# A change to a kernel

A Trainium2 kernel in raw Bass. Each change is traced through the code before it is run; then its result is given, and at the end why.

## The inputs

From the reference program:

~~~python
kernel_name = 'mk_perceiver_d4_seqx_r2_40ef1f'
~~~

The reference program's inputs, by name, type and shape:

~~~text
x: float32 [8, 64, 512]
ctx_1024: float32 [8, 512, 512]
mask_BxSxS2_ff0: float32 [8, 64, 512]
L0_xattn_Wq: float32 [512, 512]
L0_xattn_bq: float32 [512]
L0_xattn_Wk: float32 [512, 512]
L0_xattn_bk: float32 [512]
L0_xattn_Wv: float32 [512, 512]
L0_xattn_bv: float32 [512]
L0_xattn_Wo: float32 [512, 512]
L0_xattn_bo: float32 [512]
L0_attn_w_qkv: float32 [1536, 512]
L0_attn_w_proj: float32 [512, 512]
L0_ffn_ln_scale: float32 [512]
L0_ffn_ln_bias: float32 [512]
L0_ffn_gate_w: float32 [8, 512]
L0_ffn_Wg: float32 [8, 512, 1024]
L0_ffn_Wu: float32 [8, 512, 1024]
L0_ffn_Wd: float32 [8, 1024, 512]
L0_ffn_sWg: float32 [512, 1024]
L0_ffn_sWu: float32 [512, 1024]
L0_ffn_sWd: float32 [1024, 512]
L1_xattn_Wq: float32 [512, 512]
L1_xattn_Wk: float32 [512, 512]
L1_xattn_Wv: float32 [512, 512]
L1_xattn_Wo: float32 [512, 512]
L1_xattn_pre_g: float32 [512]
L1_xattn_pre_b: float32 [512]
L1_xattn_ln_g: float32 [512]
L1_xattn_ln_b: float32 [512]
L1_attn_in_proj_W: float32 [4096, 512]
L1_attn_in_proj_b: float32 [4096]
L1_attn_conv_w: float32 [1024, 4]
L1_attn_conv_b: float32 [1024]
L1_attn_dyn_W: float32 [96, 1024]
L1_attn_dyn_b: float32 [96]
L1_attn_dt_c: float32 [32]
L1_attn_selB_W: float32 [64, 1024]
L1_attn_selC_W: float32 [64, 1024]
L1_attn_seldt_W: float32 [32, 1024]
L1_attn_beta_W: float32 [32, 1024]
L1_attn_beta_b: float32 [32]
L1_attn_rg_W: float32 [32, 1024]
L1_attn_rg_b: float32 [32]
L1_attn_ug_W: float32 [32, 1024]
L1_attn_ug_b: float32 [32]
L1_attn_Q_W: float32 [2048, 1024]
L1_attn_out_W: float32 [512, 1024]
L1_attn_D: float32 [1024]
L1_attn_rms_w: float32 [512]
L1_attn_gn_w: float32 [1024]
L1_attn_gn_b: float32 [1024]
L1_ffn_gate_W: float32 [512, 4]
L1_ffn_gate_b: float32 [4]
L1_ffn_W1: float32 [4, 512, 512]
L1_ffn_b1: float32 [4, 512]
L1_ffn_g1: float32 [4, 512]
L1_ffn_be1: float32 [4, 512]
L1_ffn_W2: float32 [4, 512, 512]
L1_ffn_b2: float32 [4, 512]
L1_ffn_g2: float32 [4, 512]
L1_ffn_be2: float32 [4, 512]
L2_xattn_Wq: float32 [512, 512]
L2_xattn_bq: float32 [512]
L2_xattn_Wk: float32 [512, 512]
L2_xattn_bk: float32 [512]
L2_xattn_Wv: float32 [512, 512]
L2_xattn_bv: float32 [512]
L2_attn_ln1_g: float32 [2, 512]
L2_attn_ln1_b: float32 [2, 512]
L2_attn_wq: float32 [2, 512, 512]
L2_attn_bq: float32 [2, 512]
L2_attn_wk: float32 [2, 512, 512]
L2_attn_bk: float32 [2, 512]
L2_attn_wv: float32 [2, 512, 512]
L2_attn_bv: float32 [2, 512]
L2_attn_wo: float32 [2, 512, 512]
L2_attn_bo: float32 [2, 512]
L2_attn_ln2_g: float32 [2, 512]
L2_attn_ln2_b: float32 [2, 512]
L2_attn_w1: float32 [2, 512, 2048]
L2_attn_b1: float32 [2, 2048]
L2_attn_w2: float32 [2, 2048, 512]
L2_attn_b2: float32 [2, 512]
L2_attn_lnf_g: float32 [512]
L2_attn_lnf_b: float32 [512]
L2_ffn_Wg: float32 [512, 8]
L2_ffn_W1: float32 [8, 512, 2048]
L2_ffn_W2: float32 [8, 2048, 512]
L3_xattn_Wq: float32 [512, 512]
L3_xattn_bq: float32 [512]
L3_xattn_Wk: float32 [512, 512]
L3_xattn_bk: float32 [512]
L3_xattn_Wv: float32 [512, 512]
L3_xattn_bv: float32 [512]
L3_xattn_Wo: float32 [512, 512]
L3_xattn_bo: float32 [512]
L3_attn_Wq: float32 [512, 512]
L3_attn_bq: float32 [512]
L3_attn_Wk: float32 [512, 512]
L3_attn_bk: float32 [512]
L3_attn_Wv: float32 [512, 512]
L3_attn_bv: float32 [512]
L3_attn_Wo: float32 [512, 512]
L3_attn_bo: float32 [512]
L3_attn_W1: float32 [512, 2048]
L3_attn_b1: float32 [2048]
L3_attn_W2: float32 [2048, 512]
L3_attn_b2: float32 [512]
L3_attn_g1: float32 [512]
L3_attn_beta1: float32 [512]
L3_attn_g2: float32 [512]
L3_attn_beta2: float32 [512]
L3_ffn_gate_w: float32 [32, 512]
L3_ffn_gate_b: float32 [32]
L3_ffn_w1: float32 [32, 513, 2048]
L3_ffn_w2: float32 [32, 2049, 512]
~~~

## The kernel

This version passes the check below. Parts that the changes do not touch are left out, as marked.

~~~python
from contextlib import ExitStack, contextmanager
import numpy as np
import concourse.bass as bass
from concourse import mybir
F32 = mybir.dt.float32
ACT = mybir.ActivationFunctionType
ALU = mybir.AluOpType
X = mybir.AxisListType.X
P = 128
B, S, D = 8, 64, 512
N = B * S
T = N // P
C = D // P
SK = 512
KC = SK // P
# ... lines 16 to 21 left out
    def up(self, n=1):
        self.made += n * Signal.times
        return self.sem, n
    def at(self, n):
        return self.sem, self.base + n
@contextmanager
def repeat(eng, n):
    with eng.Fori(0, n) as i:
        Signal.times = n
        yield i
        Signal.times = 1
class Chain:
    def __init__(self, eng, steps, i=0, per=0):
        self.eng, self.steps, self.i, self.per = eng, steps, i, per
        self.start = steps.made
        self.n = 0
    def __call__(self, ins):
        ins.then_inc(*self.steps.up())
        self.n += 1
        self.eng.wait_ge(self.steps.sem, self.start + self.n + (self.i * self.per if self.per else 0))
    def end(self):
        assert not self.per or self.n == self.per, (self.n, self.per)
# ... lines 44 to 66 left out
        self.ps = ctx.enter_context(nc.psum_tensor("banks", [P, 8, 512], F32))
# ... lines 68 to 210 left out
def linear_features(m, outs, kchunks=C, sent=None, ahead=None, beside=None, on_pool=None):
# ... lines 212 to 215 left out
    with m.block() as block:
        first = (sent.sem, sent.made) if sent else landed[0].at(16)
# ... lines 218 to 224 left out
        def _(pe):
            for n, (o, mm) in enumerate(work):
                _, _, buf, srcT, _, _ = outs[o]
                if mm == 0:
                    pe.wait_ge(*(landed[o].at(16) if o else first))
# ... lines 230 to 237 left out
        def take(eng, mine, signal):
            for n, (o, mm) in enumerate(work):
                if on_act[n] != mine:
                    continue
                dstT, _, _, _, bias, f = outs[o]
                eng.wait_ge(*product.at(n + 1))
                if mine:
                    eng.activation(dstT[:, mm, :], m.ps[:, n % 4, :], f,
                                   bias=0.0 if bias is None else bias[:, mm:mm + 1]).then_inc(*signal.up())
# ... lines 247 to 302 left out
class HalfNorm:
    def __init__(self, m, src, n, eps, scale=None, bias=None, vectors=None, again=None, once=None, banks=(4, 5),
# ... lines 305 to 307 left out
        self.scale, self.bias, self.banks = scale, bias, banks
# ... lines 309 to 329 left out
        for half in range(2):
# ... lines 331 to 362 left out
    def take(self, act, half):
# ... lines 364 to 366 left out
        for c in range(C):
# ... lines 368 to 374 left out
            act.activation(out, bank, ACT.Identity,
                           bias=0.0 if self.bias is None else self.bias[:, c:c + 1],
                           scale=1.0 if self.scale is None else self.scale[:, c:c + 1]).then_inc(*self.taken.up())
class HalfFeatures:
    def __init__(self, m, outs, norm, banks, share=False):
        self.m, self.outs, self.norm, self.banks = m, outs, norm, banks
        self.work = [(o, mm) for o in range(len(outs)) for mm in range(outs[o][1].shape[2] // P)]
        self.G = len(self.work)
        self.share = share
        self.product, self.taken_a, self.taken_v = m.sig("half_product"), m.sig("half_taken_act"), m.sig("half_taken_dve")
    def on_act(self, q):
        return not self.share or self.outs[self.work[q % self.G][0]][3] != ACT.Identity or q % 2 == 0
    def product_of(self, pe, q):
        m, R = self.m, len(self.banks)
        half, n = divmod(q, self.G)
# ... lines 390 to 393 left out
        if q >= R:
            mine = sum(self.on_act(i) == self.on_act(q - R) for i in range(q - R + 1))
# ... lines 396 to 402 left out
    def take(self, eng, q):
# ... lines 404 to 407 left out
        half, n = divmod(q, self.G)
        o, mm = self.work[n]
        dst, _, bias, f, _ = self.outs[o]
# ... lines 411 to 414 left out
        if mine:
            eng.activation(out, bank, f, bias=0.0 if bias is None else bias[:, mm:mm + 1]).then_inc(*self.taken_a.up())
        elif bias is None:
            eng.tensor_copy(out, bank).then_inc(*self.taken_v.up())
        else:
            eng.tensor_scalar(out, bank, bias[:, mm:mm + 1], None, ALU.add).then_inc(*self.taken_v.up())
def tokens_then_features(m, dst, srcT, w, kchunks, brow, add, there, norm, outs=None, also=None, ahead=None,
# ... lines 422 to 426 left out
    with m.block() as block:
# ... lines 428 to 435 left out
        def _(pe):
# ... lines 437 to 458 left out
            elif kchunks > C:
# ... lines 460 to 471 left out
            if feats:
                for q in range(EARLY, 2 * feats.G):
                    feats.product_of(pe, q)
        @block.scalar
        def _(act):
# ... lines 477 to 481 left out
            if feats:
                for q in range(EARLY, 2 * feats.G):
# ... lines 484 to 490 left out
        def _(dve):
            step = Chain(dve, step_s)
# ... lines 493 to 509 left out
            if feats:
                for q in range(2 * feats.G):
                    feats.take(dve, q)
def norm_then_features(m, norm, outs, ahead=None, on_pool=None):
    step_s = m.sig("norm_step")
    feats = HalfFeatures(m, outs, norm, (6, 7, 0, 1), share=True)
    with m.block() as block:
        send(block, ahead)
        @block.tensor
        def _(pe):
# ... lines 520 to 522 left out
            for q in range(2 * feats.G):
                feats.product_of(pe, q)
        @block.scalar
        def _(act):
            norm.take(act, 0)
            norm.take(act, 1)
            for q in range(2 * feats.G):
# ... lines 530 to 536 left out
        def _(dve):
            step = Chain(dve, step_s)
# ... lines 539 to 546 left out
            for q in range(2 * feats.G):
# ... lines 548 to 554 left out
def first_loads(m, wkb, wvb, ctxT, wk, wv):
    return [(m.sig("ctx_landed0"), (ctxT[:, 0], m.d["ctxT"][0])), (m.sig("xw_landed"), (wkb[:], wk), (wvb[:], wv))]
MIX = D // 2
def quarter(a, rows, cols):
    return a[:, 2 * rows:2 * rows + 2, MIX * cols:MIX * cols + MIX]
# ... lines 560 to 563 left out
        ins = pool.tensor_tensor(sums[:, i], a, b, op)
    step(ins)
def cross_attention(m, oT, qT, hd, scale, wkb, wvb, ctxT, kbias=None, vcol=None, mask=None, clip=None, knorm=None,
                    ahead=None, inside=None, on_pool=None, head=None):
    J = D // hd // 2
    G = P // hd
    R = 4
    RP = 2 * G
    TB = (7, 7) if G == 4 else (4, 5)
    UN = C + KC
    U = UN // J
# ... lines 575 to 577 left out
    projected, k_taken, v_taken, q_spread = s("kv_projected"), s("k_taken"), s("v_taken"), s("q_spread")
    scored, max_ready, exp_done, inverted, scaled = s("scored"), s("max_ready"), s("probs_exp"), s("sum_inverted"), s("probs_scaled")
    turned, turned_taken, attended, o_taken = s("probs_turned"), s("probs_turned_taken"), s("attended"), s("attended_taken")
    vstep, k_turned, kn_ready, kn_taken = s("xattn_step"), s("ctx_turned"), s("ctx_normed"), s("ctx_turned_taken")
    var_ready, rooted = s("ctx_var"), s("ctx_rstd")
    pre = mask is not None or clip is not None
    TBN = len(set(TB))
    few = 0 if not (mask is not None or knorm) else 2 if not knorm else C
    split = not knorm
# ... lines 587 to 592 stand in the diff
    here = 16 if head else 0
    with m.local(inside=inside, kT=[P, 2, C, SK], v=[P, 2, KC, D], qs=[P, 2, C, S],
                 pr=[P, R, SK], prT=[P, RP, KC, P], sc=[P, 2, SK if pre else 1], col=[P, 2, J, 4],
                 extra=[P, max(few, 1), SK if few else 1], extraT=[P, C if knorm else 1, SK if knorm else 1],
                 wsum=[P, 2, 5, 2, MIX if split else 1], csum=[P, 2, 3, 2, MIX if split else 1],
                 part=[P, 3, 2, MIX if split else 1], bsum=[P, 2]) as \
            (kT, v, qs, pr, prT, sc, col, extra, extraT, wsum, csum, part, bsum), \
            m.block() as block:
        ps = m.ps
        def ctx_at(par, b):
            return ctx_landed[par].at(8 * b + 8 * par + (0 if par else here))
        def target(kind, par, keys, cols):
            return quarter(v[:, par], keys, cols) if kind else quarter(kT[:, par], cols, keys)
# ... lines 606 to 611 stand in the diff
            with repeat(eng, B // 2 - 1) as i:
                step = Chain(eng, steps, i, per) if per else None
                body(2 * i, 0, False, step)
                body(2 * i + 1, 1, False, step)
                if per:
                    step.end()
            step = Chain(eng, steps) if per else None
            body(B - 2, 0, True, step)
            body(B - 1, 1, True, step)
        @block.sync
        def _(sp):
            if head:
                start_loads(sp, head_loads[:2])
            if knorm:
# ... lines 626 to 628 left out
            sp.dma_start(ctxT[:, 1], m.d["ctxT"][1]).then_inc(*ctx_landed[1].up(16))
            if head:
                sp.wait_ge(*feats.product.at(2 * feats.G))
            if knorm:
# ... lines 633 to 640 left out
            def body(b, par, last, _):
                if mask is not None and not (last and par == 1):
                    sp.wait_ge(*max_ready.at(J * b + 1))
                    load_mask(b + 1, 1 - par)
                if not last:
                    sp.wait_ge(*(multiplied.at(PROD * b + 1) if split else projected.at(UN * b + UN)))
                    sp.dma_start(ctxT[:, par], m.d["ctxT"][b + 2]).then_inc(*ctx_landed[par].up(16))
                    if knorm:
                        sp.wait_ge(*k_turned.at(C * b + 2 * C))
                        sp.dma_start(extra[:], m.d["ctx"][b + 2]).then_inc(*tok_landed.up(16))
            if split:
                sp.wait_ge(*projected.at(UN))
            run(sp, body)
        @block.gpsimd
        def _(pool):
            for signal, n in ((o_taken, 1), (turned_taken, TBN), *([(multiplied, 1), (joined, 4)] if split else [])):
# ... lines 657 to 659 left out
            def mix_context(b, par, step):
                pool.wait_ge(*ctx_at(par, b))
                c11, c12, c21, c22 = (quarter(ctxT[:, par], j, i) for i in range(2) for j in range(2))
# ... lines 663 to 666 left out
                pool.tensor_tensor(c12, c12, c22, ALU.subtract).then_inc(*mixed.up())
            def offsets(b, par, kind, step):
                n, done = 6 * b + 3 * kind, 4 + 8 * b + 4 * kind
                pool.wait_ge(*copied.at(n + 2))
                step(pool.tensor_tensor(part[:, 2], part[:, 2], part[:, 0], ALU.subtract))
                pool.wait_ge(*copied.at(n + 3))
                step(pool.tensor_tensor(part[:, 2], part[:, 2], part[:, 1], ALU.subtract))
# ... lines 674 to 684 stand in the diff
                step = Chain(pool, pstep)
                pool.wait_ge(*w_landed.at(2 * here))
                pool.tensor_tensor(bsum[:], kbias[:, 0:2], kbias[:, 2:4], ALU.add)
# ... lines 688 to 694 stand in the diff
                    pool.tensor_tensor(m.rstd[:], m.den[:], m.minus_half[:], ALU.pow).then_inc(*rooted.up())
            if head:
                on_pool_last(pool)
            if on_pool:
                on_pool(pool)
        @block.tensor
        def _(pe):
            def unit(b, par, u, first=False):
                if u == 0:
                    pe.wait_ge(*(ctx_landed[par].at(8 * b + 8 * par + (0 if par else here))))
                    if knorm:
                        pe.wait_ge(*kn_taken.at(C * b + C))
                if u < 2:
                    if not first:
                        pe.wait_ge(*v_taken.at(KC * b + u - 1))
                elif u < C + 2:
                    pe.wait_ge(*k_taken.at(C * b + u - 1))
                else:
                    pe.wait_ge(*v_taken.at(KC * b + u - C - 1))
                for k in range(C):
                    if u < C:
                        ins = pe.matmul(ps[:, u % 2, :], wkb[:, k, u * P:(u + 1) * P],
                                        (extraT if knorm else ctxT[:, par])[:, k, :], start=(k == 0), stop=(k == C - 1))
                    else:
                        r = u - C
                        ins = pe.matmul(ps[:, u % 2, :], ctxT[:, par, k, r * P:(r + 1) * P], wvb[:, k, :],
                                        start=(k == 0), stop=(k == C - 1))
                ins.then_inc(*projected.up())
            def quarter_product(b, par, n):
                kind, i = divmod(n, 7)
                w, c = (wvb if kind else wkb), ctxT[:, 1 - par]
# ... lines 726 to 738 left out
                else:
                    pe.wait_ge(*joined.at(8 * b + 4 * kind + (i + 3 if i < 2 else i)))
# ... lines 741 to 745 left out
                ins.then_inc(*multiplied.up())
            def turn_context(b, c, first=False):
                if c == 0:
                    pe.wait_ge(*kn_ready.at(b + 1))
                if not (first and c == 0):
                    pe.wait_ge(*kn_taken.at(C * b + c))
# ... lines 752 to 763 stand in the diff
            def scores(par, g):
                for r in range(G):
                    rows = slice(hd * r, hd * r + hd)
                    for half in range(2):
                        c = 2 * g + half
                        ins = pe.matmul(ps[S * half:S * half + S, 2 + r, :], qs[rows, par, c, :], kT[rows, par, c, :],
                                        start=True, stop=True)
                ins.then_inc(*scored.up())
            if head:
# ... lines 773 to 775 left out
                for q in range(2 * feats.G):
                    feats.product_of(pe, q)
                    if q >= feats.G:
                        turn_context(0, q - feats.G, True)
                pe.wait_ge(*feats.taken_a.at(feats.G))
                pe.wait_ge(*feats.taken_v.at(feats.G))
            elif knorm:
# ... lines 783 to 785 left out
            for u in range(UN):
                unit(0, 0, u, True)
                if u == C + 1:
                    await_scores(0, 0, True)
                    scores(0, 0)
                if knorm and u >= C:
# ... lines 792 to 801 stand in the diff
                    for k in range(KC):
                        for r in range(G):
                            rows = slice(hd * r, hd * r + hd)
                            ins = pe.matmul(ps[rows, 6, c * S:(c + 1) * S], v[:, par, k, c * P + hd * r:c * P + hd * r + hd],
                                            prT[:, G * g + r, k, S * half:S * half + S],
                                            start=(k == 0), stop=(k == KC - 1))
# ... lines 808 to 819 stand in the diff
                        ins = pe.transpose(ps[:, TB[j % 2], k * P:(k + 1) * P], pr[:, j % R, k * P:(k + 1) * P],
                                           m.ident[:])
                    ins.then_inc(*turned.up())
                    if j + 2 == G:
# ... lines 824 to 841 stand in the diff
        def _(act):
            def spread(b, par, first=False):
                if not first:
                    act.wait_ge(*scored.at(2 * b - 1))
                act.activation(qs[:, par, :, :], qT[:].rearrange("p c (b n) -> p b c n", b=B)[:, b, :, :], ACT.Copy)\
                   .then_inc(*q_spread.up())
            def take_k(b, par, u):
                act.wait_ge(*projected.at(UN * b + u + 1))
                act.activation(kT[:, par, u, :], ps[:, u % 2, :], ACT.Identity,
                               bias=0.0 if kbias is None else kbias[:, u:u + 1]).then_inc(*k_taken.up())
            def copy_quarters(b, par, n):
                kind, i = divmod(n, 7)
# ... lines 854 to 856 left out
                if i == 0:
                    act.wait_ge(*joined.at(8 * b + 4 * kind + 4))
                src, dst = halves(n % 2), part[:, (2, 0, 1)[i]]
                if kind:
                    act.activation(dst, src, ACT.Copy).then_inc(*copied.up())
                else:
                    for r in range(2):
                        bias = bsum[:, r:r + 1] if i == 0 else kbias[:, 2 * i - 2 + r:2 * i - 1 + r]
                        ins = act.activation(dst[:, r, :], src[:, r, :], ACT.Identity, bias=bias)
                    ins.then_inc(*copied.up())
            def take_context(b, c, first=False):
                act.wait_ge(*k_turned.at(C * b + c + 1))
                if c == 0 and not first:
                    act.wait_ge(*projected.at(UN * b - UN + C))
                act.activation(extraT[:, c, :], ps[:, 7, :], ACT.Identity, bias=knorm[1][:, c:c + 1],
                               scale=knorm[0][:, c:c + 1]).then_inc(*kn_taken.up())
            def power(b, par, j):
                act.wait_ge(*max_ready.at(J * b + j + 1))
                src = sc[:, j % 2, :] if pre else ps[:, 2 + j % G, :]
                act.activation(pr[:, j % R, :], src, ACT.Exp, bias=col[:, par, j, 1:2],
                               scale=1.0 if mask is not None else scale,
                               accum_out=col[:, par, j, 2:3]).then_inc(*exp_done.up())
            def divide(b, par, j):
                act.wait_ge(*inverted.at(J * b + j + 1))
                act.activation(pr[:, j % R, :], pr[:, j % R, :], ACT.Copy, scale=col[:, par, j, 3:4])\
                   .then_inc(*scaled.up())
            if head:
                norm.take(act, 0)
                norm.take(act, 1)
                for q in range(2 * feats.G):
                    feats.take(act, q)
                    if q >= feats.G:
                        take_context(0, q - feats.G, True)
                act.wait_ge(*feats.taken_v.at(feats.G))
            elif knorm:
                for c in range(C):
                    take_context(0, c, True)
            spread(0, 0, True)
            for u in range(C):
                take_k(0, 0, u)
# ... lines 897 to 905 stand in the diff
                end = last and par == 1
# ... lines 907 to 929 stand in the diff
            def norm_context(b, step):
                dve.wait_ge(*tok_landed.at(16 * b + 16))
                for k in range(KC):
                    ins = dve.bn_stats(m.stats[:, k, :], extra[:, k, :])
                step(ins)
                dve.memset(m.den[:], 0.0)
                for k in range(KC):
# ... lines 937 to 940 left out
                for k in range(KC):
# ... lines 942 to 944 left out
            def row_max(b, par, j, step, first=False):
                dve.wait_ge(*scored.at(2 * b + j // G + 1))
                src = ps[:, 2 + j % G, :]
                if pre and not first:
                    dve.wait_ge(*exp_done.at(J * b + j - 1))
                if mask is not None:
                    dve.wait_ge(*mask_landed[par].at(16 * b + 32 - 16 * par))
                    step(dve.scalar_tensor_tensor(sc[:, j % 2, :], src, scale, extra[:, par, :], ALU.mult, ALU.add))
                if clip is not None:
                    step(dve.tensor_scalar(sc[:, j % 2, :], src, -clip, clip, ALU.max, ALU.min))
                if pre:
                    src = sc[:, j % 2, :]
                step(dve.tensor_reduce(col[:, par, j, 0:1], src, X, ALU.max, negate=True))
                dve.tensor_scalar(col[:, par, j, 1:2], col[:, par, j, 0:1], 1.0 if mask is not None else scale, None,
                                  ALU.mult).then_inc(*max_ready.up())
            def invert(b, par, j):
                dve.wait_ge(*exp_done.at(J * b + j + 1))
                dve.reciprocal(col[:, par, j, 3:4], col[:, par, j, 2:3]).then_inc(*inverted.up())
            def take_v(b, par, r):
                dve.wait_ge(*projected.at(UN * b + C + r + 1))
                dve.tensor_copy(v[:, par, r, :], ps[:, r % 2, :]).then_inc(*v_taken.up())
            def join_quarters(b, par, n):
                kind, i = divmod(n, 7)
# ... lines 968 to 975 left out
                keys, cols = ((1, 0), (0, 1), (0, 0), (1, 1))[i - 3]
                dve.tensor_tensor(target(kind, 1 - par, keys, cols), halves(n % 2), part[:, which], ALU.add)\
                   .then_inc(*joined.up())
            if head:
                step = Chain(dve, head_step)
# ... lines 981 to 988 left out
            step = Chain(dve, vstep)
            if knorm:
                norm_context(0, step)
            if head:
                for q in range(2 * feats.G):
                    feats.take(dve, q)
            if knorm:
# ... lines 996 to 1004 stand in the diff
                end = last and par == 1
                for j in range(J):
# ... lines 1007 to 1029 stand in the diff
                if vcol is None:
                    ins = dve.tensor_copy(dst, src)
                else:
                    ins = dve.tensor_tensor(dst, src, vcol.unsqueeze(2).to_broadcast([P, C, S]), ALU.add)
                ins.then_inc(*o_taken.up())
            run(dve, body, 2 * ((2 if pre else 1) * J + (2 if knorm else 0)))
def attention(m, z, qT, kT, wv, wo, v_sent, out_sent, scale, vrow=None, orow=None, clip=None, bound=None, custom=False,
# ... lines 1037 to 1042 left out
    v_done, v_taken, v_ready = s("self_values"), s("self_values_taken"), s("self_value_extras")
    turned, turned_taken, attended, normed = s("self_turned"), s("self_turned_taken"), s("self_attended"), s("self_normed")
    o_turned, o_taken, product, added, step_s = s("self_o_turned"), s("self_o_taken"), s("self_product"), s("self_added"), s("self_step")
    with m.local(inside=inside, sc=[P, 2, H, S], prT=[P, 2, H2, P], v=[P, B, H2, W], o=[P, 2, D], oT=[P, 2, C, P], col=[P, T, 4, H],
                 vbias=[P, H2, hd], edge=[P, S], mix=[P, D]) as (sc, prT, v, o, oT, col, vbias, edge, mix), \
            m.block() as block:
        ps = m.ps
        send(block, ahead)
        if rope:
# ... lines 1052 to 1055 left out
            half_of = lambda n: (qT, kT)[n // C][:, n % C, :]
# ... lines 1057 to 1076 left out
        def _(pe):
            def scores(t):
                if t:
                    pe.wait_ge(*scores_taken.at(t))
                for c in range(R):
                    for side in range(2):
                        cols = slice(t * P + S * side, t * P + S * side + S)
                        for r in range(R):
                            rows = slice(hd * r, hd * r + hd)
                            ins = pe.matmul(ps[S * side:S * side + S, r, c * S:(c + 1) * S], qT[rows, c, cols], kT[rows, c, cols],
# ... lines 1087 to 1096 left out
            def turn_probs(t, g):
                if g == 0:
                    pe.wait_ge(*powered.at(t + 1))
                if t == 0 and g == 0:
                    pe.wait_ge(*v_taken.at(1))
# ... lines 1102 to 1107 left out
            def attend(t):
                pe.wait_ge(*turned_taken.at(2 * t + 2))
                if t:
                    pe.wait_ge(*normed.at(t))
                else:
                    pe.wait_ge(*v_taken.at(T))
                    if not custom:
                        pe.wait_ge(*v_ready.at(1))
                for i in range(H2):
                    for side in range(2):
                        for q in range(2):
                            keys = slice(64 * q, 64 * q + 64)
                            ins = pe.matmul(ps[S * side:S * side + S, 5 + q, W * i:W * i + W],
                                            prT[keys, t % 2, i, S * side:S * side + S], v[keys, 2 * t + side, i, :],
                                            start=True, stop=True)
                if custom:
                    for side in range(2):
                        for q in range(2):
                            keys = slice(64 * q, 64 * q + 64)
                            ins = pe.matmul(ps[S * side:S * side + S, 5 + q, 256:512], m.ones[keys, 0:S],
                                            v[keys, 2 * t + side, :, :].rearrange("p i n -> p (i n)"), start=True, stop=True)
                ins.then_inc(*attended.up())
            def turn_output(t):
                if t == 0:
                    run_idle(m, pe, OUT[t], 12 if custom else 8)
                elif t == 1:
                    pe.wait_ge(*scores_taken.at(T))
                elif t == 2:
# ... lines 1136 to 1171 left out
            attend(0)
            turn_probs(1, 0)
            scores(T - 1)
            for t in range(T - 1):
                turn_probs(t + 1, 1)
                turn_output(t)
                attend(t + 1)
# ... lines 1179 to 1185 left out
            if feats:
# ... lines 1187 to 1189 left out
                for q in range(6, 2 * feats.G):
                    feats.product_of(pe, q)
        @block.scalar
        def _(act):
# ... lines 1194 to 1196 left out
            def take_turned(t, g):
# ... lines 1198 to 1200 left out
                act.activation(prT[:, t % 2, R * g:R * g + R, :].rearrange("p g n -> p (g n)"), ps[:, 4, :], ACT.Copy)\
                   .then_inc(*turned_taken.up())
            def take_output(t):
# ... lines 1204 to 1206 left out
                act.activation(oT[:, t % 2, :, :].rearrange("p c n -> p (c n)"), ps[:, OUT[t], :], ACT.Copy).then_inc(*o_taken.up())
# ... lines 1208 to 1220 left out
            if feats:
# ... lines 1222 to 1225 left out
                for q in range(6, 2 * feats.G):
                    feats.take(act, q)
        @block.vector
        def _(dve):
            step = Chain(dve, step_s)
# ... lines 1231 to 1257 left out
            def take_values(t):
# ... lines 1259 to 1261 left out
                if vrow is None:
                    dve.tensor_copy(dst, src).then_inc(*v_taken.up())
                else:
                    if t == 0:
                        dve.wait_ge(*v_ready.at(2 if custom else 3))
                    dve.tensor_tensor(dst, src, vbias[:].unsqueeze(1).to_broadcast([P, 2, H2, hd]), ALU.add)\
                       .then_inc(*v_taken.up())
# ... lines 1269 to 1354 left out
def L0_xattn_and_attn(m):
# ... lines 1356 to 1359 left out
    with m.local(qT=[P, C, N], oT=[P, C, N], w=[P, C, D], bo=[P, D], b=[P, 3, C],
                 wkb=[P, C, D], wvb=[P, C, D], ctxT=[P, 2, C, SK], bound=[P, S], zero=[P, D]) as \
# ... lines 1362 to 1377 left out
        kT, wv = ctxT[:, 0], ctxT[:, 1]
# ... lines 1379 to 1384 left out
def L3_xattn(m, chunks, bo):
# ... lines 1386 to 1388 left out
    oT, w, qT, wkb, wvb = (slots(i, 1).rearrange("p (k n) -> p k n", k=C) for i in range(5))
    ctxT = slots(5, 2).rearrange("p (b k n) -> p b k n", b=2, k=C)
# ... lines 1391 to 1398 left out
def L0_ffn(m):
# ... lines 1400 to 1402 left out
    SLOTS = 2 * N // H + E - 1
# ... lines 1404 to 1443 left out
    with m.local(ring=[P, R, C * F], gw=[P, C, E], gws=[P, 2, C, E], ln=[P, 2, C], before=[P, E, E], place=[P, E]) as \
# ... lines 1445 to 1464 left out
        with m.local(hs=[P, FC, N], xt=[P, 2, D], xT=[P, 2, C, P], sg=[P, 2, HALF], h=[P, F], hT=[P, FC, P], o=[P, 2, D],
# ... lines 1466 to 1649 left out
            def _(act):
# ... lines 1651 to 1665 left out
                for p, group in enumerate(GROUPS):
# ... lines 1667 to 1677 left out
                    act.activation(o[:, p % 2, :], ps[:, 6, :], ACT.Copy).then_inc(*o_taken.up())
                    if p == OWN_AFTER:
                        act.wait_ge(*own_turned.at(1))
                        act.activation(hotsT[:], ps[:, 4, :], ACT.Copy).then_inc(*own_taken.up())
# ... lines 1682 to 1812 left out
def L1_xattn(m, big, rmsw, attn_loads):
# ... lines 1814 to 1816 left out
    with m.local(inside=big, qT=[P, C, N], oT=[P, C, N], w=[P, C, D], pre=[P, 2, C], ln=[P, 2, C], rows=[P, 2, D],
                 wkb=[P, C, D], wvb=[P, C, D], ctxT=[P, 2, C, SK]) as (qT, oT, w, pre, ln, rows, wkb, wvb, ctxT):
# ... lines 1819 to 1833 left out
        cross_attention(m, oT, qT, 64, 1.0 / temp, wkb, wvb, ctxT, clip=10000.0 * temp, inside=big[:, used:],
                        knorm=(pre[:, 0, :], pre[:, 1, :]), ahead=(out_sent, (w, d["L1_xattn_Wo"])), head=head)
        L1_xattn_output(m, oT, w, out_sent, ln, rows[:, 0, :], wvb, wkb, ctxT[:, 0], qT, rmsw, attn_loads)
def L1_xattn_output(m, oT, w, out_sent, ln, grow, rowsn, lnT, part, gelu, rmsw, attn_loads):
# ... lines 1838 to 1841 left out
    with m.block() as block:
        ps = m.ps
# ... lines 1844 to 1879 left out
        def _(act):
            def take(t):
                act.wait_ge(*turned.at(t + 1))
                for c in range(C):
                    ins = act.activation(lnT[:, c, t * P:(t + 1) * P], ps[:, 4 + t % 2, c * P:(c + 1) * P], ACT.Identity,
                                         bias=ln[:, 1, c:c + 1], scale=ln[:, 0, c:c + 1])
# ... lines 1886 to 1938 left out
def L1_ffn(m, ring, before, gbias, first_sent):
# ... lines 1940 to 1943 left out
    first, second, var_ready, rooted = s("e_first"), s("e_second"), s("e_var"), s("e_rstd")
# ... lines 1945 to 1948 left out
    with m.local(w1b=[P, C, D], w2=[P, 2, C, D], h=[P, 2, T, D], hT=[P, 2, C, N], b2=[P, E, D], g1=[P, E, C], be1=[P, E, C],
# ... lines 1950 to 1952 left out
        ps = m.ps
# ... lines 1954 to 1956 left out
        def _(sp):
# ... lines 1958 to 1965 left out
            for e in range(2):
                sp.wait_ge(*first.at(T * e + T))
# ... lines 1968 to 1982 left out
            def up(e):
                if e == 0:
                    pe.wait_ge(first_sent.sem, first_sent.made)
                else:
                    pe.wait_ge(*w1_landed[e % 2].at(16 if e < 3 else 32))
                if e == 1:
                    pe.wait_ge(*centred.at(1))
                if e >= 2:
                    pe.wait_ge(*combined.at(e - 1))
                products(e, m.yT, w1[e % 2], b1, first)
# ... lines 1993 to 2108 left out
def L2_xattn_and_attn(m, first, second, gw, gate_sent, disp, next_loads):
# ... lines 2110 to 2117 left out
    with m.local(b=[P, 2, C], bv=[P, D], ctx=[P, 2, 2, KC, D]) as (b, bv, ctx):
        q2T = disp[:].rearrange("p t e n -> p (t e n)").rearrange("p (c n) -> p c n", c=C)
        ctxT = first[:].rearrange("p (t b) c n -> p t b c n", t=2)
# ... lines 2121 to 2130 left out
        with m.local(pr=[P, 2, SK], prT=[P, 2, KC, P], o=[P, 2, D],
# ... lines 2132 to 2142 left out
            def _(pe):
# ... lines 2144 to 2166 left out
                def attend(t):
                    pe.wait_ge(*ctx_landed[t % 2].at(16 * (t // 2)))
                    pe.wait_ge(*taken.at(t + 1))
                    if t >= 2:
                        pe.wait_ge(*scaled.at(t - 1))
                    for k in range(KC):
                        for half in range(2):
                            ins = pe.matmul(ps[64 * half:64 * half + 64, 4 + t % 2, :],
                                            prT[:, t % 2, k, 64 * half:64 * half + 64], ctx[:, t % 2, half, k, :],
                                            start=(k == 0), stop=(k == KC - 1))
                    ins.then_inc(*attended.up())
# ... lines 2178 to 2201 left out
            def _(act):
# ... lines 2203 to 2208 left out
                def take_output(t):
                    act.wait_ge(*o_turned.at(t + 1))
                    act.activation(m.yT[:, :, t * P:(t + 1) * P], ps[:, 6, :].rearrange("p (c n) -> p c n", c=C),
                                   ACT.Copy).then_inc(*o_taken.up())
# ... lines 2213 to 2221 left out
            def _(dve):
                step = Chain(dve, step_s)
                def row_max(t):
                    dve.wait_ge(*scored.at(t + 1))
                    step(dve.tensor_reduce(col[:, t, 0:1], ps[:, t % 2, :], X, ALU.max, negate=True))
                    step(dve.tensor_tensor(col[:, t, 1:2], col[:, t, 0:1], qb[:, t:t + 1], ALU.subtract))
                    dve.tensor_scalar(col[:, t, 2:3], col[:, t, 1:2], qb[:, t:t + 1], scale, ALU.add, ALU.mult)\
                       .then_inc(*max_ready.up())
# ... lines 2230 to 2280 left out
        up = wa.rearrange("p (k n) -> p k n", k=C)
# ... lines 2282 to 2310 left out
        self.before = [s.made for s in self.landed]
# ... lines 2312 to 2354 left out
        ps = m.ps
# ... lines 2356 to 2418 left out
    with m.local(first=[P, 4, C, 512], second=[P, 3, C, 512], gw=[P, C, E], before=[P, E, E], earlier=[P, P], place=[P, E],
                 disp=[P, T, E, 64]) as (first, second, gw, before, earlier, place, disp):
# ... lines 2421 to 2426 left out
def L2_ffn(m, first, held, before, earlier, place, disp, w1_landed):
# ... lines 2428 to 2437 left out
    with m.local(xT=[P, C, E, SL], cmbT=[P, PAIRS, N], fourth=[P, C, 512], wb=[P, 2, 4, 4, D], hq=[P, 2, 512], hT=[P, 4, 512],
# ... lines 2439 to 2441 left out
        ps = m.ps
# ... lines 2443 to 2464 left out
            def up(p, g):
                n = 4 * p + g
                pe.wait_ge(*w1_landed[0][g].at(16 * p))
                pe.wait_ge(*w1_landed[1][g].at(16 * p + (0 if g < 3 else 16)))
                if n >= 2:
                    pe.wait_ge(*gelu_done.at(n - 1))
                for k in range(C):
                    for i in range(2):
                        ins = pe.matmul(ps[HALF * i:HALF * i + HALF, g % 2, :], xT[:, k, 2 * p + i, :], wa[i][g][:, k, :],
                                        start=(k == 0), stop=(k == C - 1))
                ins.then_inc(*up_done.up())
# ... lines 2476 to 2536 left out
        def _(act):
            act.wait_ge(*centred.at(1))
            act.activation(sc[:], sc[:], ACT.Exp).then_inc(*powered.up())
            for t in (1, 3):
                act.wait_ge(*gathered.at(t + 1))
                act.activation(xT[:, :, :, 16 * t:16 * t + 16], ps[:, t, :].rearrange("p (c e n) -> p c e n", c=C, e=E),
                               ACT.Copy).then_inc(*gather_act.up())
# ... lines 2544 to 2608 left out
def L3_ffn(m, chunks, vectors, gw, gb, b1c, b2c, fold):
# ... lines 2610 to 2623 left out
    with m.local(kept=[P, 2, S], mT=[P, C, E, B], keb=[P, groups + 1, S], b2r=[P, D], h=[P, FC, B4], mine=[P, 2, C, B4],
# ... lines 2625 to 2627 left out
        ps = m.ps
# ... lines 2629 to 2711 left out
        def _(act):
            act.wait_ge(*b2_turned.at(1))
            act.activation(b2r[:], ps[:, 7, :], ACT.Copy).then_inc(*b2_copied.up())
# ... lines 2715 to 2721 left out
            act.activation(both[:, 1, :], ps[:, 3, :], ACT.Copy).then_inc(*merged_a.up())
            act.wait_ge(*mine_ready.at(1))
            act.activation(mT[:].rearrange("p c e (t h) -> p h c t e", h=2)[:, 1],
                           ps[:, 3, :].rearrange("p (c t e) -> p c t e", c=C, t=T), ACT.Copy).then_inc(*m_taken_a.up())
            act.wait_ge(*zeroed.at(1))
            for e in range(E):
                act.wait_ge(*up_done(e))
                act.activation(hq, ps[:, 0, :], ACT.Copy).then_inc(*h_copied.up())
# ... lines 2730 to 2741 left out
                act.activation(part, ps[:, 2, :], ACT.Copy).then_inc(*parts_copied.up())
# ... lines 2743 to 2859 left out
        self.bias = scratch[1][:, 1024:1024 + NS]
        self.dt_c = scratch[1][:, 1536:1536 + H]
        self.weights = scratch[2][:, 0:NC * NS].rearrange("p (c n) -> p c n", c=NC)
class Fillers:
    SLOTS = 4
# ... lines 2865 to 2869 left out
        self.before = [x.made for x in self.landed]
# ... lines 2871 to 2879 left out
    def load(self, sp):
        f = self.loaded
        self.loaded += 1
        if f >= self.SLOTS:
            last = f - self.SLOTS
            sp.wait_ge(self.done.sem, self.done0 + self.first_unit[last] + (2 if self.jobs[last][0] == "key" else 1))
# ... lines 2886 to 2896 left out
        job, ps, m = self.jobs[f], self.m.ps, self.m
# ... lines 2898 to 2909 left out
    def take(self, act, x):
# ... lines 2911 to 2913 left out
        if job[0] == "key":
            c = job[1]
            act.activation(self.pairs[:, 4 + i, c, :], bank, ACT.Identity,
                           bias=self.inb[:, 8 * (1 + i) + c:8 * (1 + i) + c + 1]).then_inc(*self.taken.up())
        else:
            act.activation(self.qv[:, job[2], job[1], :], bank, ACT.Copy).then_inc(*self.taken.up())
    def wait_taken(self, eng, x):
        eng.wait_ge(self.taken.sem, self.taken0 + x + 1)
def L1_values(m, qv, u, wv, vectors, small, sel, mean, vecs, convw, inb, fill):
# ... lines 2923 to 2927 left out
    with m.block() as block:
        ps = m.ps
# ... lines 2930 to 2966 left out
        def _(act):
            def activate(c):
                act.wait_ge(*convolved.at(c + 1))
                act.activation(u[:, c, :], u[:, c, :], ACT.Silu, bias=vecs[:, 0, c:c + 1]).then_inc(*activated.up())
            for n in range(NC):
                act.wait_ge(*product.at(n + 1))
                act.activation(v[:, n, :], ps[:, 4 + n % 4, :], ACT.Identity, bias=inb[:, n:n + 1]).then_inc(*taken.up())
# ... lines 2974 to 2990 left out
def L1_states(m, pairs, u, quantT, sel, tmp, small, fill):
# ... lines 2992 to 3006 left out
    with m.block() as block:
        ps = m.ps
# ... lines 3009 to 3056 left out
        def _(act):
# ... lines 3058 to 3060 left out
            act.activation(n3, n3, ACT.Ln, bias=1.0).then_inc(*to_dve.up())
# ... lines 3062 to 3175 left out
def L1_outputs(m, pairs, u, qv, quantT, sel, tmp, vecs, inb, mean, zw, fill, ow, out_sent, gw, gate_sent, loads,
# ... lines 3177 to 3183 left out
    left, last = fill.first_unit[8] + 14, len(fill.units)
# ... lines 3185 to 3189 left out
    with m.block() as block:
        ps = m.ps
        @block.sync
        def _(sp):
# ... lines 3194 to 3196 left out
            sp.wait_ge(fill.done.sem, fill.done0 + last)
            start_loads(sp, expert_loads)
        @block.tensor
        def _(pe):
# ... lines 3201 to 3207 left out
            def gates(n):
                if n == 0:
                    pe.wait_ge(z_sent.sem, z_sent.made)
                    fill.wait_taken(pe, last - 1)
# ... lines 3212 to 3465 left out
~~~

## The check

Each version is built for the chip and then run in the instruction-level simulator with its race detector on. The run must end, and the outputs must be finite and agree with the reference within bounds. A version can fail by a data race, a semaphore race, a deadlock, NaN or inf, wrong values, a read of memory that it has not written, or a refusal by the build. The simulator fills memory that was never written with NaN and refuses most reads of bytes that still belong to an earlier tile.

## Change 1, to the kernel above

~~~diff
--- before.py
+++ after.py
@@ -587,6 +587,10 @@
     PROD = 14
     wmixed, mixed, multiplied, copied = s("weights_mixed"), s("ctx_mixed"), s("quarters_product"), s("quarters_copied")
     offset, joined, pstep = s("quarters_offset"), s("quarters_joined"), s("mix_step")
+    end_keys, end_keys_taken = s("last_keys_product"), s("last_keys_taken")
+    end_values, end_values_taken = s("last_values_product"), s("last_values_taken")
+    KEYS_AT = (3, 3, 3, 3, 2, 2, 0, 0)
+    VALUES_AT = ((0,) * 6 + (1, 1), (1,) * 6 + (0, 0)) if J == 8 else ((0, 0, 2, 1), (2, 1, 1, 1))
     norm, outs, head_loads, on_pool_last = head or (None, None, None, None)
     feats = HalfFeatures(m, outs, norm, (6, 0, 1, 4), share=True) if head else None
     head_step = s("head_step")
@@ -606,6 +610,9 @@
         def quarters_of(j):
             first = 7 * (j // 4) + 2 * (j % 4)
             return range(first, first + (2 if j % 4 < 3 else 1))
+        def end_parts(side, j):
+            first = sum(VALUES_AT[0]) * side + sum(VALUES_AT[side][:j])
+            return range(first, first + VALUES_AT[side][j])
         def halves(bank):
             return ps[:, bank, :].rearrange("p (r n) -> p r n", r=2)
         def run(eng, body, per=0, steps=vstep):
@@ -674,11 +681,9 @@
                 for i in range(2):
                     pool.wait_ge(*joined.at(done + i + 1))
                     pool.tensor_tensor(part[:, i], target(kind, par, 1 - i, i), part[:, 2], ALU.add).then_inc(*offset.up())
-            def body(b, par, last, step):
-                if last and par == 1:
-                    return
+            def body(b, par, mixes, step):
                 offsets(b, 1 - par, 0, step)
-                if not last:
+                if mixes:
                     mix_context(b + 2, par, step)
                 offsets(b, 1 - par, 1, step)
             if split:
@@ -688,7 +693,14 @@
                 mix_weights(pool, step, wkb, wsum[:, 0])
                 mix_weights(pool, step, wvb, wsum[:, 1])
                 mix_context(1, 1, step)
-                run(pool, body, 10, pstep)
+                with repeat(pool, B // 2 - 2) as i:
+                    step = Chain(pool, pstep, i, 10)
+                    body(2 * i, 0, True, step)
+                    body(2 * i + 1, 1, True, step)
+                    step.end()
+                step = Chain(pool, pstep)
+                body(B - 4, 0, True, step)
+                body(B - 3, 1, False, step)
             if knorm:
                 with repeat(pool, B) as b:
                     pool.wait_ge(*var_ready.at(b + 1))
@@ -752,12 +764,14 @@
                 for k in range(KC):
                     ins = pe.transpose(ps[:, 7, k * P:(k + 1) * P], extra[:, k, c * P:(c + 1) * P], m.ident[:])
                 ins.then_inc(*k_turned.up())
-            def await_scores(b, g, first=False):
+            def await_scores(b, g, first=False, end=False):
                 if not first:
                     pe.wait_ge(*exp_done.at(J * b + G * g))
                 if g == 0:
                     pe.wait_ge(*q_spread.at(b + 1))
-                    if split and not first:
+                    if split and end:
+                        pe.wait_ge(*end_keys_taken.at(C))
+                    elif split and not first:
                         pe.wait_ge(*joined.at(8 * b))
                     else:
                         pe.wait_ge(*k_taken.at(C * b + C))
@@ -792,10 +806,33 @@
                     turn_context(1, u - C)
             if split:
                 pe.wait_ge(*v_taken.at(KC))
-            def attend(b, par, g):
+            def last_keys(n):
+                u, k = divmod(n, C)
+                if n == 0:
+                    pe.wait_ge(*ctx_at(1, B - 1))
+                if k == 0:
+                    pe.wait_ge(*(joined.at(8 * (B - 2) + 3 + u) if u < 2 else end_keys_taken.at(u - 1)))
+                ins = pe.matmul(ps[:, u % 2, :], wkb[:, k, u * P:(u + 1) * P], ctxT[:, 1, k, :],
+                                start=(k == 0), stop=(k == C - 1))
+                if k == C - 1:
+                    ins.then_inc(*end_keys.up())
+            def last_values(n):
+                half, r = divmod(n, KC)
+                if n >= 2:
+                    pe.wait_ge(*end_values_taken.at(n - 1))
+                else:
+                    pe.wait_ge(*(end_keys_taken.at(C - 1 + n) if split else k_taken.at(C * B - 1 + n)))
+                for k in range(C):
+                    ins = pe.matmul(ps[:, n % 2, 0:MIX], ctxT[:, 1, k, r * P:(r + 1) * P],
+                                    wvb[:, k, MIX * half:MIX * half + MIX], start=(k == 0), stop=(k == C - 1))
+                ins.then_inc(*end_values.up())
+            def attend(b, par, g, end=False):
                 pe.wait_ge(*turned_taken.at(TBN + J * b + G * g + G))
+                if end:
+                    pe.wait_ge(*end_values_taken.at(KC * g + KC))
+                elif g == 0:
+                    pe.wait_ge(*(joined.at(8 * b + 4) if split else v_taken.at(KC * b + KC)))
                 if g == 0:
-                    pe.wait_ge(*(joined.at(8 * b + 4) if split else v_taken.at(KC * b + KC)))
                     pe.wait_ge(*o_taken.at(b + 1))
                 for half in range(2):
                     c = 2 * g + half
@@ -808,12 +845,13 @@
                 ins.then_inc(*attended.up())
             def body(b, par, last, _):
                 end = last and par == 1
+                keys = 0
                 for j in range(J):
                     n = J * b + j
                     if j + 2 == G:
                         await_scores(b, 1)
                     elif j + 2 == J and not end:
-                        await_scores(b + 1, 0)
+                        await_scores(b + 1, 0, end=last)
                     pe.wait_ge(*scaled.at(n + 1))
                     pe.wait_ge(*turned_taken.at(n + 1))
                     for k in range(KC):
@@ -824,18 +862,28 @@
                         scores(par, 1)
                     elif j + 2 == J and not end:
                         scores(1 - par, 0)
-                    if not end and split:
+                    if last:
+                        if not end and split:
+                            for keys in range(keys, keys + KEYS_AT[j]):
+                                last_keys(keys)
+                            keys += KEYS_AT[j] > 0
+                        elif not end:
+                            for u in range(U * j, min(U * j + U, C)):
+                                unit(b + 1, 1 - par, u)
+                        for n in end_parts(par, j):
+                            last_values(n)
+                    elif split:
                         for n in quarters_of(j):
                             quarter_product(b, par, n)
-                    elif not end:
+                    else:
                         for u in range(U * j, U * j + U):
                             unit(b + 1, 1 - par, u)
-                            if knorm and not last and u >= C:
+                            if knorm and u >= C:
                                 turn_context(b + 2, u - C)
                     if j % G == G - 1:
-                        attend(b, par, j // G)
-                    if end and j + 1 < J:
-                        pe.wait_ge(*(joined.at(8 * B - 4) if split else v_taken.at(KC * B)))
+                        attend(b, par, j // G, end)
+                    if end and not VALUES_AT[1][j] and j + 1 < J:
+                        pe.wait_ge(*end_values_taken.at(2 * KC - 1))
                         run_idle(m, pe, 0, 6)
             run(pe, body)
         @block.scalar
@@ -897,9 +945,19 @@
             if knorm:
                 take_context(1, 0)
                 take_context(1, 1)
+            def take_last_keys(u):
+                act.wait_ge(*end_keys.at(u + 1))
+                act.activation(kT[:, 1, u, :], ps[:, u % 2, :], ACT.Identity,
+                               bias=0.0 if kbias is None else kbias[:, u:u + 1]).then_inc(*end_keys_taken.up())
+            def take_last_values(n):
+                half, r = divmod(n, KC)
+                act.wait_ge(*end_values.at(n + 1))
+                act.activation(v[:, 1, r, MIX * half:MIX * half + MIX], ps[:, n % 2, 0:MIX], ACT.Copy)\
+                   .then_inc(*end_values_taken.up())
             for j in range(2):
                 power(0, 0, j)
-                divide(0, 0, j)
+                if j == 0:
+                    divide(0, 0, 0)
                 if knorm:
                     take_context(1, 2 + j)
             def body(b, par, last, _):
@@ -907,23 +965,32 @@
                 for j in range(J):
                     if j == 0 and not end:
                         spread(b + 1, 1 - par)
+                    if j + 1 < J:
+                        divide(b, par, j + 1)
+                    elif not end:
+                        divide(b + 1, 1 - par, 0)
                     if j + 2 < J:
                         power(b, par, j + 2)
                     elif not end:
                         power(b + 1, 1 - par, j + 2 - J)
-                    if not end and split:
+                    if last:
+                        if not end and split:
+                            for u in range(sum(KEYS_AT[:j]) // C, sum(KEYS_AT[:j + 1]) // C):
+                                take_last_keys(u)
+                        elif not end:
+                            for u in range(U * j, min(U * j + U, C)):
+                                take_k(b + 1, 1 - par, u)
+                        for n in end_parts(par, j):
+                            take_last_values(n)
+                    elif split:
                         for n in quarters_of(j):
                             copy_quarters(b, par, n)
-                    elif not end:
+                    else:
                         for u in range(U * j, U * j + U):
                             if u < C:
                                 take_k(b + 1, 1 - par, u)
-                            elif knorm and not last:
+                            elif knorm:
                                 take_context(b + 2, u - C)
-                    if j + 2 < J:
-                        divide(b, par, j + 2)
-                    elif not end:
-                        divide(b + 1, 1 - par, j + 2 - J)
             run(act, body)
         @block.vector
         def _(dve):
@@ -996,9 +1063,9 @@
                 norm_context(1, step)
             take_v(0, 0, 0)
             take_v(0, 0, 1)
-            for j in range(2):
-                row_max(0, 0, j, step, True)
-                invert(0, 0, j)
+            row_max(0, 0, 0, step, True)
+            invert(0, 0, 0)
+            row_max(0, 0, 1, step, True)
             take_v(0, 0, 2)
             take_v(0, 0, 3)
             def body(b, par, last, step):
@@ -1007,23 +1074,23 @@
                     dve.wait_ge(*turned.at(J * b + j + 1))
                     dve.tensor_copy(prT[:, j % RP, :, :], ps[:, TB[j % 2], :].rearrange("p (k n) -> p k n", k=KC))\
                        .then_inc(*turned_taken.up())
+                    if j + 1 < J:
+                        invert(b, par, j + 1)
+                    elif not end:
+                        invert(b + 1, 1 - par, 0)
                     if j + 2 < J:
                         row_max(b, par, j + 2, step)
                     elif not end:
                         row_max(b + 1, 1 - par, j + 2 - J, step)
                     if j == 0 and knorm and not last:
                         norm_context(b + 2, step)
-                    if not end and split:
+                    if not last and split:
                         for n in quarters_of(j):
                             join_quarters(b, par, n)
-                    elif not end:
+                    elif not last:
                         for u in range(U * j, U * j + U):
                             if u >= C:
                                 take_v(b + 1, 1 - par, u - C)
-                    if j + 2 < J:
-                        invert(b, par, j + 2)
-                    elif not end:
-                        invert(b + 1, 1 - par, j + 2 - J)
                 dve.wait_ge(*attended.at(2 * b + 2))
                 dst = oT[:].rearrange("p c (b n) -> p b c n", b=B)[:, b, :, :]
                 src = ps[:, 6, 0:C * S].rearrange("p (c n) -> p c n", c=C)
~~~

### Trace

1. Hunks in order.
 - Setup: four semaphores (`end_keys`, `end_keys_taken`, `end_values`, `end_values_taken`) and the tables `KEYS_AT` and `VALUES_AT`.
 - `end_parts` slices the value units 0 to 7 over the last two bodies.
 - GpSimd: batch 7 is no longer mixed or offset; the loop is written out as 2 trips plus bodies 4 and 5.
 - `await_scores`: the split version waits on `end_keys_taken` for batch 7.
 - PE: `last_keys` and `last_values` use banks 0 and 1; `attend` gets new waits; the `run_idle` condition changes.
 - ACT: `take_last_keys` writes `kT[:, 1]`, `take_last_values` writes `v[:, 1]`, and `divide` moves from j+2 to j+1.
 - DVE: `invert` moves likewise, and joins and `take_v` stop in the last pair.

2. Do the tables cover all the work? `quarters_of` spreads 14 products over j = 0..7, so split means J = 8, G = 4, banks `TB = (7, 7)`. `KEYS_AT` sums to 16 = 4 units times 4 chunks. The reused variable `keys` runs 0..2, then 3 after `keys += KEYS_AT[j] > 0`; 3..5, then 6; 6..8; 9..11; 12,13; 14,15; then 16 with an empty range. No chunk is skipped or repeated. On ACT the cumulative sums over 4 give u=0 at j=1, u=1 at j=2, u=2 at j=3 and u=3 at j=5, the steps where PE finishes those units. `VALUES_AT` sums to 2+6 and, for J=4, to 3+5, so n = 0..7 in both.

3. Is the context of batch 7 raw and landed? GpSimd now runs bodies 0..3, then 4 with `mixes` True (batch 6) and 5 with False. Batch 7 is therefore never mixed in place. SP loads it in body 5 after `multiplied.at(71)`: one initial count plus 14 products for each of batches 1 to 5, so every reader of batch 5 is finished. PE waits `ctx_at(1, B - 1)` = 8*7+8 = 64, the fourth load of 16 into that slot. The full count is awaited, as the Trainium skill's DMA page demands. Two trip bodies keep the 10 chained steps that `Chain(pool, pstep, i, 10)` asserts, since the bodies in the loop still have `mixes` True.

4. Can `last_keys(0)` hit bank 0 while DVE still joins batch 6? `joined` starts at 4 and gains 8 per batch, so it ends at 52. Product 12 sits in bank 0 and its join brings 51; product 13 sits in bank 1 and brings 52. The waits `joined.at(8 * (B - 2) + 3 + u)` are 51 and 52. For u = 2, 3 the waits are `end_keys_taken` 1 and 2, freeing the same bank. Partial groups stay open between steps, but transposes use bank 7, scores 2 to 5 and attention 6, so nothing clears their bits; the skill's PSUM page limits `first_mm` to its own bank.

5. Values: n = 0 waits `end_keys_taken.at(3)` (u=2, bank 0) and n = 1 waits 4 (bank 1). Without split, `k_taken` 31 and 32 play the same part. Later n waits n-1 taken, which covers n-2 in the same bank. Output width 256 fp32 fits a bank, and ACT may read PSUM and write SBUF.

6. Could ACT overwrite `kT[:, 1]` or `v[:, 1]` while batch 5 is being used? PE's scores and attention of batch 5 precede these matmuls in its program, and the tensor page states that MATMULs complete in order. ACT waits on the new product. The earlier DVE joins of those slots are ordered through the `joined` wait on PE.

7. Is attention of batch 7 given whole operands? `attend(..., end)` needs 4 values for g=0, covering columns 0..255, which is c = 0, 1; g=1 needs 8. With J=8, n=3 is issued at j=1 and attend at j=3; n=7 at j=5 and attend at j=7. With J=4, n=3 is issued at j=0 before attend at j=1. At j=3, `last_values(7)` precedes attend, and ACT's step 3 has no divide or power in front of it. These waits can be met. Scores of batch 7 at j=6 need `end_keys_taken.at(4)`, raised by ACT at j=5.

8. Knorm units: J=4, U=2 gives u = 0,1 then 2,3, then `range(4, 4)` and `range(6, 4)`, both empty. u=0 waits `v_taken` 27 and u=1 waits 28, the final values of batch 6. `kn_taken.at(32)` comes from `turn_context(b + 2)` in body 5, not a last body. DVE skips only the batch 7 `take_v`, whose old waiters are gone: the value units of batch 7 that waited for it are no longer run through `unit`, `attend` uses `end_values_taken`, and the idle wait was replaced.

9. Does moving divide and invert form a cycle? PE step j needs divide j. ACT issues it in step j-1, on DVE's invert j in step j-1, which follows the copy of transposes j-1 and needs power j from ACT step j-2. Each link goes backwards. At j = J-2, DVE's row_max of the next batch waits for scores issued by PE in that step, behind `exp_done` of power J-1 from ACT step J-3. The next batch's keys were joined in steps 0 to 3. At start, power 0, divide 0, power 1 on ACT match row_max 0, invert 0, row_max 1 on DVE.

10. Are reused slots still protected without the later divide? `power(j+2)` overwrites `pr[(j+2) % 4]`, last used by j-2; it waits for row_max j+2, after `turned` for step j, so those transposes ended. `sc[j % 2]` in row_max(j+2) has `exp_done.at(J*b+j+1)`, so power j has read it. Divide reads exp data through `inverted`, itself behind `exp_done`.

11. `run_idle` in bank 0 occurs only at j=6 of the last body for J=8. It waits for 7 taken values, so n=6, the last user of bank 0, was read. For J=4 no entry is zero.

12. Unseen: `on_pool` now starts earlier on GpSimd, its content is left out, and the allocator behind `s(...)` is not shown. Neither gives a fault on the printed lines. The new semaphores each have one incrementing engine and monotone waits.

13. Weighing: nothing followed to a failure. The riskiest new access is `last_keys(0)` writing bank 0 behind DVE's joins, closed by `joined.at(8 * (B - 2) + 3 + u)`; the next is the batch 7 attention, closed by `end_values_taken.at(KC * g + KC)`. The forecast is a pass, with residual risk in the earlier `on_pool`.

Verdict before the run: it passes the check (chance of passing: 83 in 100).

### Result

The version passed the check. It also gave the right result on a Trainium2 chip.

## Why change 1 passed

A near version deadlocked:

~~~text
DeadlockException: Deadlock detected!
simulate(): machine quiescent with 36 timeline(s) still parked — deadlock:
  core 0 I-6592: parked on SemWait { wait: SyncWait { sync_type: semaphore, id: 125, ant_name: Some("mask_landed1_27"), wait_mode: sem_ge_imm, wait_value: Some(135), wait_reg: None }, receive_overhead_ns: 29 }
  core 0 I-6925: parked on SemWait { wait: SyncWait { sync_type: semaphore, id: 159, ant_name: Some("tokens_quarter_used_62"), wait_mode: sem_ge_imm, wait_value: Some(34), wait_reg: None }, receive_overhead_ns: 8 }
[cut]
~~~

From that version to this one:

~~~diff
--- before.py
+++ after.py
@@ -883,5 +883,5 @@
                     if j % G == G - 1:
                         attend(b, par, j // G, end)
-                    if end and J - 3 < j + 1 < J:
+                    if end and not VALUES_AT[1][j] and j + 1 < J:
                         pe.wait_ge(*end_values_taken.at(2 * KC - 1))
                         run_idle(m, pe, 0, 6)
~~~

The place most easily broken is the PE's idle wait in the last body, `pe.wait_ge(*end_values_taken.at(2 * KC - 1))`, which asks for 7 taken value units. `L1_xattn` passes head size 64, so J = 4. There `VALUES_AT[1]` is `(2, 1, 1, 1)`, and three units precede it. The PE therefore issues n = 3, 4 at j = 0, n = 5 at j = 1, n = 6 at j = 2 and n = 7 at j = 3.

`not VALUES_AT[1][j]` is false at all four steps, so no idle wait occurs. For J = 8 it admits only j = 6, after n = 6 went out at j = 4.

The near version's `J - 3 < j + 1 < J` admits j = 1 and 2 for J = 4. At j = 1 only six units have been issued, and the seventh stands behind the wait in the PE's own order, so the machine stops.

The message's `wait_value: Some(135)` likely is this wait: 135 = 128 + 7, on a reused semaphore that still carries its first owner's name, `mask_landed1`, whose last printed wait is 16*7 + 32 - 16 = 128. The message names no engine; the wait for 34 is not pinned.

The rule comes from the code: an engine must not await work it issues later. The near version on a chip: not run.

The trace in hindsight. The forecast was right. Step 11 decided it: "`run_idle` in bank 0 occurs only at j=6 of the last body for J=8" and "For J=4 no entry is zero" are both true of the printed condition, and they keep out the near version's stop. It treats the wait mainly as protection of bank 0 and does not spell out that n = 6 is issued at j = 4. Recounts agree: 71, 64, 51 and 52, 27 and 28, and 16 key chunks. One phrase is false: step 12 says the new semaphores have "monotone waits", but for J = 8 at j = 6 of body 6 the PE waits `end_keys_taken` for 4 in `await_scores` and then for 3 in `last_values(0)`. This is harmless, because the lower count is already reached. Step 13 ranks `last_keys(0)` as riskiest; no run shown tests that wait alone. Step 12 rests on left-out lines: the pass settles the doubts over `on_pool` and `s(...)` for this build.

To carry over. When an engine waits mid-loop for a count of units that it issues itself under a per-step table, check for every table variant that the awaited unit is issued before that wait in the engine's own order; a condition on the loop index that suits one J can stop another.
